# A change to a kernel

A Trainium2 kernel in raw Bass. Each change is traced through the code before it is run; then its result is given, and at the end why.

## The kernel

This version passes the check below. Parts that the changes do not touch are left out, as marked.

~~~python
from contextlib import ExitStack
import concourse.bass as bass
from concourse import mybir
P = 128
F32 = mybir.dt.float32
BF16 = mybir.dt.bfloat16
I32 = mybir.dt.int32
ALU = mybir.AluOpType
ACT = mybir.ActivationFunctionType
AX = mybir.AxisListType
NUM_HEADS = 16
EPS = 1e-5
MASKED = -1e30
LOWEST = -3e38
DMA = 16
def build(nc, x, ctxT, wqT, bq, wkT, bk, wvT, bv, woT, bo, gwT, wupT, wdnT, sgT, suT, sdT, out):
    B, S, D = x.shape
    H = NUM_HEADS
    DK = D // H
    HG = P // 32
    NG = H // HG
    HH = P // DK
    C = D // P
    QT = S // P
    N = B * S
    T = N // P
    E = gwT.shape[1]
    HALF = sgT.shape[1]
    M = HALF // P
    TOP_K = 2
    NT = (TOP_K * N + E * (P - 1)) // P
    NT += 1 - NT % 2
    SCALE = float(DK) ** -0.5
    Q_PART = (0, 0, 1, 1, 0, 2)
    K_PART = (0, 1, 0, 1, 2, 0)
    ROWS = DK * len(Q_PART)
    assert S == 512 and D == 256 and H == 2 * HH and ROWS == 96
    with ExitStack() as ctx:
        def sb(name, shape, dt=F32):
            return ctx.enter_context(nc.sbuf_tensor(name, shape, dt))
        def sem(name):
            return ctx.enter_context(nc.semaphore(name))
        xg = nc.dram_tensor("x_by_slot", (NT * P, D), F32, kind="Internal").ap()
        yg = nc.dram_tensor("y_by_slot", (NT * P, D), F32, kind="Internal").ap()
        A = ctx.enter_context(nc.psum_tensor("set_a", [P, 4, 512], F32))
        Bk = ctx.enter_context(nc.psum_tensor("set_b", [P, 4, 512], F32))
        pv_bank = Bk[:, 3, :]
        xs_all = sb("x_res", [P, T, D])
        wdn = sb("w_down", [P, M, E * D])
        wsg = sb("w_sg", [P, C, HALF])
        wsu = sb("w_su", [P, C, HALF])
        wsd = sb("w_sd", [P, M, D])
        gw = sb("gate_w", [P, C, E])
        ident = sb("ident", [P, P])
        identb = sb("identb", [P, P], BF16)
# ... lines 56 to 69 left out
        KB = 256
        REGION = 140 * KB
        region = sb("region", [P, REGION])
        used = [0]
        def part(words, restart=False):
            if restart:
                used[0] = 0
            lo = used[0]
            used[0] += words
            assert used[0] <= REGION, used[0] / KB
            return region[:, lo:lo + words]
        xnT = part(C * N).rearrange("p (c n) -> p c n", c=C)
# ... lines 82 to 93 left out
        mrows = part(S // 2).bitcast(BF16)
        vaug = part(QT * H * 32).rearrange("p (k h w) -> p k h w", k=QT, h=H)
        oT = part(NG * S).rearrange("p (g n) -> p g n", g=NG)
        attn = part(QT * D).rearrange("p (k d) -> p k d", k=QT)
        attnT = part(C * S).rearrange("p (c n) -> p c n", c=C)
        cV = part(C * S).rearrange("p (c n) -> p c n", c=C)
        wq = part(C * D).rearrange("p (c n) -> p c n", c=C)
        wk = part(C * D).rearrange("p (c n) -> p c n", c=C)
        wv = part(C * D).rearrange("p (c n) -> p c n", c=C)
        wo = part(C * D).rearrange("p (c n) -> p c n", c=C)
        bv_bc = part(D)
        bo_bc = part(D)
        rc = part(QT * H).rearrange("p (k h) -> p k h", k=QT)
        bqc = part(2)
        bkc = part(2)
        xs = [attn, attnT.rearrange("p c (k d) -> p (c k) d", d=D)]
        zeros = oT[:, 3, 0:D]
        xn2 = part(T * D, restart=True).rearrange("p (t d) -> p t d", t=T)
        xn2T = part(C * N).rearrange("p (c n) -> p c n", c=C)
        wup = part(C * E * 2 * HALF).rearrange("p (c n) -> p c n", c=C)
        sg = part(M * S).rearrange("p (m n) -> p m n", m=M)
        hT = part(M * S).rearrange("p (m n) -> p m n", m=M)
        TE = T * E
        def te():
            return part(TE).rearrange("p (t e) -> p t e", e=E)
        lg, io, io8, oh1, oh2, ra, rb, rslot = (te() for _ in range(8))
        selb = part(TE // 2).bitcast(BF16).rearrange("p (t e) -> p t e", e=E)
        m1, m2, i1, i2, dl, ex, sm = (part(T) for _ in range(7))
        k128 = part(E * T).rearrange("p (e k) -> p e k", e=E)
        upto = part(E * E).rearrange("p (a b) -> p a b", a=E)
        tot, tiles_of, ends, base = (part(E) for _ in range(4))
        ee = part(E * E).rearrange("p (a b) -> p a b", a=E)
# ... lines 126 to 135 left out
        NYB = 4
        yb = part(NYB * TOP_K * D).rearrange("p (a k d) -> p a k d", a=NYB, k=TOP_K)
        ld_x = [sem(f"ld_x{b}") for b in range(B)]
        ld_qk, ld_ctx0, ld_ctx, ld_v, ld_o, ld_cv, ld_moe, ld_up = (sem(n) for n in
            ("ld_qk", "ld_ctx0", "ld_ctx", "ld_v", "ld_o", "ld_cv", "ld_moe", "ld_up"))
        zero_ready, xg_zeroed = sem("zero_ready"), sem("xg_zeroed")
        consts, pads, fills = sem("consts"), sem("pads"), sem("fills")
        st_done, ln_step, std_ready, xs_ready = sem("st_done"), sem("ln_step"), sem("std_ready"), sem("xs_ready")
        mean_done, kept, xnT_ready = sem("mean_done"), sem("kept"), sem("xnT_ready")
# ... lines 145 to 150 left out
        pv_full, pv_free = sem("pv_full"), sem("pv_free")
# ... lines 152 to 155 left out
        rconsts, scattered = sem("rconsts"), sem("scattered")
        s_up, s_sg, s_h, s_y, s_yfree = (sem(n) for n in ("s_up", "s_sg", "s_h", "s_y", "s_yfree"))
        e_in = [sem("e_in0"), sem("e_in1")]
        e_out = [sem("e_out0"), sem("e_out1")]
# ... lines 160 to 163 left out
        def heads_in_pair(k):
            return max(2, min(HG, 1024 // ((k + 1) * P)) & ~1)
        def heads_in_bank(k):
            return 1 if k < 2 else min(HG, 512 // (S - k * P))
        R_JOBS = [(k, h, heads_in_pair(k)) for k in range(QT - 1, -1, -1) for h in range(0, HG, heads_in_pair(k))]
        A_GRP = len(R_JOBS)
        A_PRO = 3 + 2 * A_GRP
        A_PER = NG * A_GRP + 2 + 2 + 1 + 1
        A_ALL = A_PRO + B * A_PER - 2 * A_GRP - 3
        S_JOBS = [(k, h, heads_in_bank(k)) for k in range(QT) for h in range(0, HG, heads_in_bank(k))]
        S_N = len(S_JOBS)
        B_SLOT = S_N + 1
        SLOT = [("R", 0), ("R", 1), ("PV", 0), ("R", 2), ("PV", 1),
                ("S", 0), ("R", 3), ("S", 1), ("R", 4), ("S", 2), ("S", 3), ("R", 5), ("S", 4), ("S", 5),
                ("S", 6), ("S", 7), ("PV", 2), ("PV", 3), ("S", 8), ("MAX", 0), ("S", 9), ("S", 10)]
        MAX_AT = 9
        assert [n for kind, n in SLOT if kind == "R"] == list(range(A_GRP))
        assert [n for kind, n in SLOT if kind == "S"] == list(range(S_N))
        A_TILES = [range(i, min(i + 3, C * QT)) for i in range(0, C * QT, 3)]
        NA = len(A_TILES)
        B_GRP0 = B + 1
        B_ATT = B_GRP0 + B_SLOT
        B_PER = NG * B_SLOT + NA
        B_LAST = B_ATT + B * B_PER - B_SLOT - 1 - NA
        B_LN2 = [B_LAST, B_LAST + C, B_LAST + 2 * C + NA, B_LAST + 3 * C + NA]
        assert B == 4
        assert A_PER % 2 == 0 and B_PER % 3 == 0 and B_SLOT % 3 == 0
        def bank(par):
            return Bk[:, (par - B) % 3, :]
        def pair(bank_set, n):
            return bank_set[:, n % 2 * 2:n % 2 * 2 + 2, :]
        block = ctx.enter_context(nc.Block())
        @block.sync
        def _(sp):
            x_t = x.rearrange("b (k p) d -> b p k d", p=P)
            def load_x(b):
                sp.dma_start(xs_all[:, b * QT:(b + 1) * QT, :], x_t[b]).then_inc(ld_x[b], DMA)
            def load_ctx(b, done):
                sp.dma_start(cT[:, :, b * S:(b + 1) * S],
                             ctxT[b].rearrange("(c p) n -> p c n", p=P)[:, :, 0:S]).then_inc(done, DMA)
            load_x(0)
            for w, w_dram in ((wq, wqT), (wk, wkT)):
                sp.dma_start(w, w_dram.rearrange("(c p) n -> p c n", p=P)).then_inc(ld_qk, DMA)
            sp.dma_start(bqc, bq).then_inc(ld_qk, DMA)
            sp.dma_start(bkc, bk).then_inc(ld_qk, DMA)
# ... lines 209 to 215 left out
                load_ctx(b, ld_ctx)
            sp.dma_start(wo, woT.rearrange("(c p) n -> p c n", p=P)).then_inc(ld_o, DMA)
            sp.dma_start(bo_bc, bo.partition_broadcast(P)).then_inc(ld_o, DMA)
            def stack(half, u):
                for a, (dst, order) in enumerate(((qstack, Q_PART), (kstack, K_PART))):
                    sp.wait_ge(parts_ready, 2 * u + a + 1)
                    for j, part_of in enumerate(order):
                        sp.dma_start(dst[DK * j:DK * (j + 1), half, :, :],
                                     parts[:, a, part_of, :]).then_inc(rows_in[half], DMA)
            def max_rows(g, n):
                sp.wait_ge(b_free, n + 1)
                h = g % 2 * HG
                sp.dma_start(qstack[ROWS:ROWS + 3, g // 2, h:h + HG, :], mrows[0:3 * HG, :]).then_inc(max_in, DMA)
            stack(0, 0)
            stack(1, 1)
            sp.wait_ge(fills, 2)
            sp.dma_start(xg.rearrange("(t p) d -> p t d", p=P),
                         zeros.rearrange("p (o d) -> p o d", o=1).to_broadcast([P, NT, D])).then_inc(xg_zeroed, DMA)
            sp.dma_start(wsg[:], sgT.rearrange("(c p) n -> p c n", p=P)).then_inc(ld_moe, DMA)
            sp.dma_start(wsu[:], suT.rearrange("(c p) n -> p c n", p=P)).then_inc(ld_moe, DMA)
            sp.dma_start(wsd[:], sdT.rearrange("(c p) n -> p c n", p=P)).then_inc(ld_moe, DMA)
            sp.dma_start(gw[:], gwT.rearrange("(c p) n -> p c n", p=P)).then_inc(ld_moe, DMA)
            max_rows(0, B_GRP0 - 1)
            for m in range(M):
                sp.dma_start(wdn[:, m, :], wdnT[m * P:(m + 1) * P]).then_inc(ld_moe, DMA)
            def batch(b, final):
                n_b = B_ATT + b * B_PER
                if not final:
                    sp.wait_ge(a_full, A_PRO + b * A_PER - 1)
                    sp.dma_start(cV, ctxT[bass.ds(b + 1, 1)].rearrange("o (c p) n -> p (o c) n", p=P)[:, :, 0:S]
                                 ).then_inc(ld_cv, DMA)
                max_rows(2, n_b + MAX_AT)
                if not final:
                    sp.wait_ge(b_full, n_b + B_SLOT)
                    stack(0, 2 * b + 2)
                max_rows(3, n_b + B_SLOT + MAX_AT)
                if not final:
                    max_rows(0, n_b + 2 * B_SLOT + MAX_AT)
                    sp.wait_ge(b_full, n_b + 3 * B_SLOT)
                    stack(1, 2 * b + 3)
                    max_rows(1, n_b + 3 * B_SLOT + MAX_AT)
            max_rows(1, B_GRP0 + MAX_AT)
            with sp.Fori(0, B - 1) as b:
                batch(b, False)
            batch(B - 1, True)
            sp.wait_ge(a_free, A_ALL)
            for c in range(C):
                sp.dma_start(wup[:, c, :], wupT[c * P:(c + 1) * P]).then_inc(ld_up, DMA)
            xg_t = xg.rearrange("(t p) d -> t p d", p=P)
            yg_t = yg.rearrange("(t p) d -> t p d", p=P)
            sp.wait_ge(scattered, DMA * TOP_K * T)
            for a in range(2):
                sp.dma_start(e_x[:, a, :], xg_t[a]).then_inc(e_in[a], DMA)
            for t in range(2, 5):
                sp.wait_ge(e_xt, t - 1)
                sp.dma_start(e_x[:, t % 2, :], xg_t[t]).then_inc(e_in[t % 2], DMA)
            with sp.Fori(0, (NT - 5) // 2) as i:
                for a in (1, 0):
                    t = 2 * i + (1 if a else 2)
                    sp.wait_ge(e_xt, t + 3)
                    sp.dma_start(e_x[:, a, :], xg[bass.ds((t + 4) * P, P), :]).then_inc(e_in[a], DMA)
                    sp.wait_ge(e_yr, t + 1)
                    sp.dma_start(yg[bass.ds((t - 1) * P, P), :], e_y[:, 1 - a, :]).then_inc(e_out[1 - a], DMA)
            for t in range(NT - 5, NT):
                sp.wait_ge(e_yr, t + 2)
# ... lines 281 to 287 left out
        def _(pool):
            g = nc.gpsimd
            g.memset(ident[:], 0.0).then_inc(pads, 1)
            pool.wait_ge(pads, 1)
            g.affine_select(out=ident[:], in_=ident[:], compare_op=ALU.not_equal, fill=1.0, base=0,
                            pattern=[[-1, P]], channel_multiplier=1).then_inc(consts, 1)
# ... lines 294 to 296 left out
            g.memset(onesb[:], 1.0).then_inc(pads, 1)
            pool.wait_ge(pads, 5)
            g.affine_select(out=identb[:], in_=identb[:], compare_op=ALU.not_equal, fill=1.0, base=0,
                            pattern=[[-1, P]], channel_multiplier=1).then_inc(consts, 1)
            g.affine_select(out=maskb[:], in_=maskb[:], compare_op=ALU.is_ge, fill=MASKED, base=0,
                            pattern=[[-1, P]], channel_multiplier=1).then_inc(consts, 1)
            g.affine_select(out=beforeb[:], in_=beforeb[:], compare_op=ALU.is_ge, fill=1.0, base=0,
                            pattern=[[-1, P]], channel_multiplier=1).then_inc(consts, 1)
            pool.wait_ge(consts, 4)
            g.memset(kstack[ROWS:P], 1.0).then_inc(fills, 1)
            pool.wait_ge(fills, 1)
            g.memset(zeros, 0.0).then_inc(fills, 1)
            g.memset(vaug, 1.0).then_inc(fills, 1)
            g.memset(credit[:, 0:1], 0.0).then_inc(s_yfree, 1)
            g.memset(credit[:, 1:2], 0.0).then_inc(e_yr, 1)
            g.memset(credit[:, 2:3], 0.0).then_inc(e_out[0], DMA)
            g.memset(credit[:, 3:4], 0.0).then_inc(e_out[1], DMA)
            pool.wait_ge(ld_o, DMA * 2)
            pool.wait_ge(xs_ready, B)
            g.tensor_tensor(xs_all[:], xs_all[:],
                            bo_bc.rearrange("p (o d) -> p o d", o=1).to_broadcast([P, T, D]),
                            ALU.add).then_inc(bo_added, 1)
            def mask_group(n, last=False):
                for k in range(QT):
                    jobs = sum(job[0] <= k for job in S_JOBS)
                    pool.wait_ge(b_free, n + jobs + (1 if jobs > MAX_AT and not last else 0))
                    pool.sem_inc(mask_turn)
                    diag = pT[k][:, :, 0:P]
                    g.affine_select(out=diag, in_=diag, compare_op=ALU.is_ge, fill=0.0, base=0,
                                    pattern=[[0, HG], [1, P]], channel_multiplier=-1).then_inc(p_masked, 1)
            mask_group(B_GRP0)
            with pool.Fori(0, B - 1) as b:
                for s in range(NG):
                    mask_group(B_ATT + b * B_PER + s * B_SLOT)
            for s in range(NG - 1):
                mask_group(B_ATT + (B - 1) * B_PER + s * B_SLOT, last=s == NG - 2)
            pool.wait_ge(a_free, A_ALL)
            g.iota(io, [[0, T], [1, E]], base=0, channel_multiplier=0,
                   allow_small_or_imprecise_dtypes=True).then_inc(rconsts, 1)
            g.iota(io8, [[0, T], [1, E]], base=E, channel_multiplier=0,
                   allow_small_or_imprecise_dtypes=True).then_inc(rconsts, 1)
            g.iota(k128, [[0, E], [P, T]], base=0, channel_multiplier=0,
                   allow_small_or_imprecise_dtypes=True).then_inc(rconsts, 1)
            g.iota(tio, [[1, NT], [0, E]], base=0, channel_multiplier=0,
                   allow_small_or_imprecise_dtypes=True).then_inc(rconsts, 1)
            g.memset(upto, 1.0).then_inc(rconsts, 1)
            pool.wait_ge(rconsts, 5)
            g.affine_select(out=upto, in_=upto, compare_op=ALU.is_ge, fill=0.0, base=0,
                            pattern=[[1, E], [-1, E]], channel_multiplier=0).then_inc(rconsts, 1)
            pool.wait_ge(xg_zeroed, DMA)
            pool.wait_ge(slots_ready, TOP_K)
            for t in range(T):
                for k in range(TOP_K):
                    g.indirect_dma_start(xg, bass.IndirectOffsetOnAxis(slots[:, k, t:t + 1], 0),
                                         xn2[:, t, :], None).then_inc(scattered, DMA)
            for a in range(2):
                pool.wait_ge(e_out[a], DMA * ((NT - a + 1) // 2 + 1))
            for t in range(T):
                if t >= NYB:
                    pool.wait_ge(comb2, t - NYB + 1)
                for k in range(TOP_K):
                    g.indirect_dma_start(yb[:, t % NYB, k, :], None, yg,
                                         bass.IndirectOffsetOnAxis(slots[:, k, t:t + 1], 0)
                                         ).then_inc(y_in[t % NYB], DMA)
        @block.tensor
        def _(pe):
            mm, tr = nc.tensor.matmul, nc.tensor.transpose
            def ln_transposes(b, rows):
                for c in range(C):
                    for j in range(QT):
                        last = tr(Bk[:, 2 * (b % 2) + c, j * P:(j + 1) * P], rows(j, c), ident[:])
                last.then_inc(b_full, 1)
            def rowmax_scores(g, j, n, par):
                pe.wait_ge(a_free, n - 1)
                k, h0, heads = R_JOBS[j]
                w = (k + 1) * P
                in_bank = heads // 2 if k else HG
                for i in range(heads):
                    h = g % 2 * HG + h0 + i
                    dst = pair(A, par)[:, i // in_bank, i % in_bank * w:(i % in_bank + 1) * w]
                    mm(dst, qstack[0:ROWS, g // 2, h, k * P:w], kstack[0:ROWS, g // 2, h, 0:w],
                       start=True, stop=False)
                    last = mm(dst[:, k * P:w], identb[:], maskb[:], start=False, stop=True)
                last.then_inc(a_full, 1)
            def maxima(n, par, g_count):
                pe.wait_ge(mparts_ready, g_count)
                pe.wait_ge(b_free, n - 2)
                for k in range(QT):
                    last = mm(bank(par)[0:3 * HG, k * P:(k + 1) * P],
                              mparts[:, k].rearrange("p i h -> p (i h)"), identb[:], start=True, stop=True)
                last.then_inc(b_full, 1)
            def scoresT(g, j, n, par):
                pe.wait_ge(b_free, n - 2)
                k, h0, heads = S_JOBS[j]
                w = S - k * P
                for i in range(heads):
                    h = g % 2 * HG + h0 + i
                    last = mm(bank(par)[:, i * w:(i + 1) * w], kstack[0:ROWS + 3, g // 2, h, k * P:(k + 1) * P],
                              qstack[0:ROWS + 3, g // 2, h, k * P:S], start=True, stop=True)
                last.then_inc(b_full, 1)
            def probs_v(g, count, k):
                if k == 0:
                    pe.wait_ge(pv_free, count)
                pe.wait_ge(p_masked, count * QT + k + 1)
                for h in range(HG):
                    last = mm(pv_bank[32 * h:32 * h + 32, k * P:S], vaug[:, k, HG * g + h, :],
                              pT[k][:, h, :], start=k == 0, stop=k == QT - 1, tile_position=(0, 32 * h))
                if k == QT - 1:
                    last.then_inc(pv_full, 1)
            def project_v(n, par, b, src=cV):
                pe.wait_ge(a_free, n - 1)
                if src is cV:
                    pe.wait_ge(ld_cv, DMA * b)
                for k in range(QT):
                    for c in range(C):
                        last = mm(pair(A, par)[:, k // 2, (k % 2) * D:(k % 2 + 1) * D],
                                  src[:, c, k * P:(k + 1) * P], wv[:, c, :], start=c == 0, stop=c == C - 1)
                last.then_inc(a_full, 1)
            def project(par, a, half, b):
                w, src = ((wq, xnT), (wk, cT))[a]
                for c in range(C):
                    last = mm(pair(A, par)[:, a, :], w[:, c, half * P:(half + 1) * P],
                              src[:, c, bass.ds(b * S, S)], start=c == 0, stop=c == C - 1)
                return last
            pe.wait_ge(consts, 1)
# ... lines 422 to 436 left out
            pe.wait_ge(consts, 4)
            pe.wait_ge(fills, 3)
            pe.wait_ge(rows_in[0], DMA * 12)
            for j in range(A_GRP):
# ... lines 441 to 468 left out
            def ln2_transposes(b):
                pe.wait_ge(xs_ready, B + b + 1)
                for c in range(C):
                    n = B_LN2[b] + c
                    pe.wait_ge(b_free, n - 2)
                    for j in range(QT):
                        last = tr(bank(n)[:, j * P:(j + 1) * P], xn2[:, b * QT + j, c * P:(c + 1) * P], ident[:])
                    last.then_inc(b_full, 1)
            def logits(b):
                if b == 0:
                    pe.wait_ge(ld_moe, DMA * (4 + M))
                pe.wait_ge(b_free, B_LN2[b] + C)
                for t in range(b * QT, (b + 1) * QT):
                    for c in range(C):
                        last = mm(pv_bank[:, t * E:(t + 1) * E], xn2T[:, c, t * P:(t + 1) * P], gw[:, c, :],
                                  start=c == 0, stop=c == C - 1)
                return last
            def batch(b, final):
                n_a, par_a = A_PRO + b * A_PER, A_PRO
                n_b, par_b = B_ATT + b * B_PER, B_ATT
                count = b * NG
                def next_half(half):
                    def projection(n, par):
                        pe.wait_ge(a_free, n - 1)
                        project(par, 0, half, b + 1)
                        project(par, 1, half, b + 1).then_inc(a_full, 1)
                    return None if final else projection
                for g in range(1, NG):
                    wait_rows = ((rows_in[1], DMA * 12 * (b + 1)) if g == 1 else
                                 (rows_in[0], DMA * 12 * (b + 2)) if g == 3 and not final else None)
                    projection = next_half(g // 2) if g != 2 else None
# ... lines 500 to 516 left out
                for i in range(2):
                    pe.wait_ge(a_free, n_a - 1)
                    for k in range(2):
                        for g in range(NG):
                            q = 2 * i + k
                            last = tr(pair(A, par_a)[:, k, g * P:(g + 1) * P], oT[:, g, q * P:(q + 1) * P], ident[:])
                    last.then_inc(a_full, 1)
                    n_a, par_a = n_a + 1, par_a + 1
                if not final:
                    project_v(n_a, par_a, b + 1)
                    n_a, par_a = n_a + 1, par_a + 1
                else:
                    ln2_transposes(1)
                    n_b, par_b = n_b + C, par_b + C
                pe.wait_ge(a_free, n_a - (0 if final else 1))
                for tiles in A_TILES:
                    pe.wait_ge(b_free, n_b - 2)
# ... lines 534 to 537 left out
                    n_b, par_b = n_b + 1, par_b + 1
                if final:
                    ln2_transposes(2)
                pe.wait_ge(a_free, n_a - 1)
# ... lines 542 to 546 left out
                last.then_inc(a_full, 1)
                if not final:
                    pe.wait_ge(a_free, n_a)
            with pe.Fori(0, B - 1) as b:
# ... lines 551 to 557 left out
            def shared_up(b, lo=0, hi=M):
                for m in range(lo, hi):
                    for w, dst in zip((wsg, wsu), gu[m]):
                        for c in range(C):
                            last = mm(dst, w[:, c, m * P:(m + 1) * P], xn2T[:, c, bass.ds(b * S, S)],
                                      start=c == 0, stop=c == C - 1)
                    last.then_inc(s_up, 1)
            def shared_down(b):
                pe.wait_ge(s_yfree, b + 1)
                for m in range(M):
                    pe.wait_ge(s_h, b * M + m + 1)
                    for j in range(QT):
                        last = mm(Bk[:, 2 + j // 2, (j % 2) * D:(j % 2 + 1) * D], hT[:, m, j * P:(j + 1) * P],
                                  wsd[:, m, :], start=m == 0 and j % 2 == 0, stop=m == M - 1,
                                  skip_group_check=True)
                last.then_inc(s_y, 1)
            pe.wait_ge(a_free, A_ALL)
            pe.wait_ge(b_free, B_LN2[B - 1] + C)
            shared_up(0, 0, 1)
            pe.wait_ge(sel_ready, 1)
            rank = Bk[:, 2, 0:TE].rearrange("p (t e) -> p t e", e=E)
            mm(rank, beforeb[:], selb, start=True, stop=False, skip_group_check=True)
            for s in range(1, T):
                mm(rank[:, s:T, :], onesb[:], selb[:, 0:T - s, :], start=False, stop=s == T - 1,
                   skip_group_check=True)
            for t in range(T):
                last = mm(Bk[:, 3, 0:E], onesb[:], selb[:, t, :], start=t == 0, stop=t == T - 1)
            last.then_inc(rank_full, 1)
            shared_up(0, 1)
            pe.wait_ge(slots_ready, TOP_K)
            shared_down(0)
            for b in range(1, B // 2):
                shared_up(b)
                shared_down(b)
            def rows_t(a):
                for c in range(C):
                    last = tr(Bk[:, 0, c * P:(c + 1) * P], e_x[:, a, c * P:(c + 1) * P], ident[:])
                last.then_inc(e_xt, 1)
            def expert(t):
                return pe.value_load(expert_of[0:1, bass.ds(t, 1)], min_val=0, max_val=E - 1)
            def up(t, a, e):
                pe.wait_ge(e_xTr, t + 1)
                for i in range(2):
                    for c in range(C):
                        last = mm(A[:, 2 * a + i, 0:HALF], e_xT[:, a, c, :],
                                  wup[:, c, bass.ds(e * (2 * HALF) + i * HALF, HALF)],
                                  start=c == 0, stop=c == C - 1)
                last.then_inc(e_up, 1)
            def hidden_t(t, a):
                pe.wait_ge(e_hr, t + 1)
                for m in range(M):
                    last = tr(Bk[:, 1, m * P:(m + 1) * P], e_h[:, a, m * P:(m + 1) * P], ident[:])
                last.then_inc(e_ht, 1)
            def down(t, a, e):
                pe.wait_ge(e_hTr, t + 1)
                pe.wait_ge(e_yr, t + 1)
                for m in range(M):
                    last = mm(Bk[:, 2, 0:D], e_hT[:, a, m, :], wdn[:, m, bass.ds(e * D, D)],
                              start=m == 0, stop=m == M - 1)
                last.then_inc(e_yf, 1)
            pe.wait_ge(s_yfree, B // 2 + 1)
            pe.wait_ge(ld_up, DMA * C)
            pe.wait_ge(kept, 1)
            pe.wait_ge(e_in[0], DMA)
            rows_t(0)
            pe.wait_ge(e_in[1], DMA)
            pe.wait_ge(e_xTr, 1)
            rows_t(1)
            up(0, 0, expert(0))
            up(1, 1, expert(1))
            hidden_t(0, 0)
            pe.wait_ge(e_in[0], 2 * DMA)
            rows_t(0)
            up(2, 0, expert(2))
            with pe.Fori(0, (NT - 3) // 2) as i:
                t = 2 * i + 1
# ... lines 634 to 642 left out
                hidden_t(t + 1, 0)
                pe.wait_ge(e_in[0], DMA * (i + 3))
                rows_t(0)
                down(t, 1, e_down)
                up(t + 3, 0, e_up_)
            e_last = [expert(t) for t in range(NT - 3, NT)]
            pe.wait_ge(e_hTr, NT - 2)
            hidden_t(NT - 2, 1)
            down(NT - 3, 0, e_last[0])
            pe.wait_ge(e_hTr, NT - 1)
            hidden_t(NT - 1, 0)
            down(NT - 2, 1, e_last[1])
            down(NT - 1, 0, e_last[2])
            pe.wait_ge(e_hTr, NT)
            pe.wait_ge(e_yr, NT + 1)
            for b in range(B // 2, B):
                shared_up(b)
                shared_down(b)
        @block.scalar
        def _(act):
            copy = lambda o, i: nc.scalar.activation(o, i, ACT.Copy)
            def deviations(i, lo, hi):
                act.wait_ge(ln_step, 5 * (i + 1))
                nc.scalar.activation(std[:, lo:hi], st_a[:, lo:hi], ACT.Sqrt).then_inc(std_ready, 1)
            deviations(0, 0, QT)
            def part1(u, n, w):
                if w is not None:
                    act.wait_ge(*w)
                for a in range(2):
                    act.wait_ge(*((val_ready, u + 1), (a_free, n + 1))[a])
                    copy(parts[:, a, 0, :], val[:, a, :]).then_inc(part1_ready, 1)
            def part2(u):
                for a in range(2):
                    act.wait_ge(rem_ready, 2 * u + a + 1)
                    copy(parts[:, a, 1, :], rem[:, a, :]).then_inc(part2_ready, 1)
# ... lines 678 to 686 left out
            def max_rows(n, par):
                act.wait_ge(b_full, n + 1)
                copy(mrows[0:3 * HG, :], bank(par)[0:3 * HG, :]).then_inc(b_free, 1)
            def exps(n, par, pv=None, rows=True):
                for j, (k, h, heads) in enumerate(S_JOBS):
                    if pv and j == MAX_AT:
                        p_v(*pv)
                    if rows and j == MAX_AT:
                        max_rows(n, par)
                        n, par = n + 1, par + 1
                    act.wait_ge(b_full, n + 1)
                    nc.scalar.activation(pT[k][:, h:h + heads, :], bank(par)[:, 0:heads * (S - k * P)],
                                         ACT.Exp).then_inc(b_free, 1)
                    n, par = n + 1, par + 1
                return n, par
            def ln2_copies(b):
                for c in range(C):
                    n = B_LN2[b] + c
                    act.wait_ge(b_full, n + 1)
                    copy(xn2T[:, c, b * S:(b + 1) * S], bank(n)).then_inc(b_free, 1)
            def p_v(g, count):
                act.wait_ge(pv_full, count + 1)
                copy(oT[:, g, :], pv_bank).then_inc(pv_free, 1)
            def batch(b, final):
                n, par = B_ATT + b * B_PER, B_ATT
                n_a = A_PRO + b * A_PER
                count = b * NG
                for g in range(1, NG):
                    if g != 2 and not final:
                        u, job = (2 * b + 2, n_a) if g == 1 else (2 * b + 3, n_a + 2 * A_GRP + 1)
                        part1(u, job, (rows_in[1], DMA * 12 * (b + 1)) if g == 1 else
                              (rows_in[0], DMA * 12 * (b + 2)))
                        part2(u)
                    n, par = exps(n, par, (g - 1, count + g - 1), not (final and g == NG - 1))
                if final:
                    deviations(2, 0, T - QT)
                    p_v(NG - 1, count + NG - 1)
                    ln2_copies(0)
                    ln2_copies(1)
                    n, par = n + 2 * C, par + 2 * C
                else:
                    n, par = exps(n, par, (NG - 1, count + NG - 1))
                for tiles in A_TILES:
                    act.wait_ge(b_full, n + 1)
                    w = len(tiles) * P
                    copy(attnT.rearrange("p c n -> p (c n)")[:, tiles[0] * P:tiles[0] * P + w],
                         bank(par)[:, 0:w]).then_inc(b_free, 1)
                    n, par = n + 1, par + 1
            max_rows(B, B)
            exps(B_GRP0, B_GRP0)
            with act.Fori(0, B - 1) as b:
                batch(b, False)
            batch(B - 1, True)
            ln2_copies(2)
            deviations(3, T - QT, T)
            ln2_copies(3)
            act.wait_ge(d_ready, 1)
            nc.scalar.activation(ex, dl, ACT.Exp).then_inc(ex_ready, 1)
            gate = [A[:, 0, :], A[:, 2, :], Bk[:, 0, :]]
            def shared_silu(b):
                for m in range(M):
                    act.wait_ge(s_up, b * M + m + 1)
                    nc.scalar.activation(sg[:, m, :], gate[m], ACT.Silu).then_inc(s_sg, 1)
            for b in range(B // 2):
                shared_silu(b)
            def rows_t(t, a):
                act.wait_ge(e_xt, t + 1)
                copy(e_xT[:, a], Bk[:, 0, 0:C * P].rearrange("p (c n) -> p c n", c=C)).then_inc(e_xTr, 1)
            def silu(t, a):
                act.wait_ge(e_up, t + 1)
                nc.scalar.activation(e_sg[:, a, :], A[:, 2 * a, 0:HALF], ACT.Silu).then_inc(e_sgr, 1)
            def hidden_t(t, a):
                act.wait_ge(e_ht, t + 1)
                copy(e_hT[:, a], Bk[:, 1, 0:M * P].rearrange("p (c n) -> p c n", c=M)).then_inc(e_hTr, 1)
            rows_t(0, 0)
            rows_t(1, 1)
            silu(0, 0)
            silu(1, 1)
            hidden_t(0, 0)
            rows_t(2, 0)
            silu(2, 0)
            with act.Fori(0, (NT - 3) // 2) as i:
                t = 2 * i + 1
                hidden_t(t, 1)
                rows_t(t + 2, 1)
                silu(t + 2, 1)
                hidden_t(t + 1, 0)
                rows_t(t + 3, 0)
                silu(t + 3, 0)
            hidden_t(NT - 2, 1)
            hidden_t(NT - 1, 0)
            for b in range(B // 2, B):
                shared_silu(b)
        @block.vector
        def _(dve):
            v = nc.vector
            def moments(i, lo, hi, seen):
                me, mo, qe, qo = (stats[:, lo:hi, k] for k in (1, 4, 2, 5))
                mean_, a, c = mean[:, lo:hi], st_a[:, lo:hi], st_c[:, lo:hi]
                dve.wait_ge(st_done, seen)
                v.tensor_tensor(mean_, me, mo, ALU.add).then_inc(ln_step, 1)
                v.tensor_tensor(c, qe, qo, ALU.add).then_inc(ln_step, 1)
                v.tensor_tensor(a, me, mo, ALU.subtract).then_inc(ln_step, 1)
                dve.wait_ge(ln_step, 5 * i + 3)
                v.scalar_tensor_tensor(out=a, in0=a, scalar=0.25, in1=a, op0=ALU.mult,
                                       op1=ALU.mult).then_inc(ln_step, 1)
                v.tensor_scalar(mean_, mean_, 0.5, None, ALU.mult).then_inc(mean_done, 1)
# ... lines 794 to 800 left out
            def normalised(b, dst):
                for j in range(QT):
                    t = b * QT + j
                    last = v.tensor_scalar(dst(j), xs_all[:, bass.ds(t, 1), :], mean[:, bass.ds(t, 1)],
                                           rstd[:, bass.ds(t, 1)], ALU.subtract, ALU.mult)
                return last
            def statistics(b):
                dve.wait_ge(ld_x[b], DMA)
                for j in range(QT):
                    v.bn_stats(stats[:, b * QT + j, :], xs_all[:, b * QT + j, :]).then_inc(st_done, 1)
            def values(n, half, par):
                dve.wait_ge(a_full, n + 1)
                for a, (bias, scale) in enumerate(((bqc, SCALE), (bkc, 1.0))):
                    last = v.tensor_scalar(val[:, a, :], pair(A, par)[:, a, :], bias[:, half:half + 1], scale,
                                           ALU.add, ALU.mult)
                    last.then_inc(a_free if a else val_ready, 1)
            def remainders(u):
                for a in range(2):
                    dve.wait_ge(part1_ready, 2 * u + a + 1)
                    v.tensor_tensor(rem[:, a, :], val[:, a, :], parts[:, a, 0, :], ALU.subtract).then_inc(rem_ready, 1)
            def part3(u):
                for a in range(2):
                    dve.wait_ge(part2_ready, 2 * u + a + 1)
                    last = v.tensor_tensor(parts[:, a, 2, :], rem[:, a, :], parts[:, a, 1, :], ALU.subtract)
                    last.then_inc(parts_ready, 1)
# ... lines 826 to 833 left out
            def add_v(n, par):
                dve.wait_ge(a_full, n + 1)
                vv = pair(A, par).rearrange("p a (k h i) -> p (a k) h i", k=2, h=H)
                bb = bv_bc.rearrange("p (o h i) -> p o h i", o=1, h=H).to_broadcast([P, QT, H, DK])
                v.tensor_tensor(vaug[:, :, :, 0:DK], vv, bb, ALU.add).then_inc(a_free, 1)
            dve.wait_ge(fills, 3)
            dve.wait_ge(ld_v, DMA * 2)
            add_v(2, 2)
# ... lines 842 to 848 left out
            def rowmax(j, n, par):
                k, h, heads = R_JOBS[j]
                dve.wait_ge(a_full, n + 1)
                if k:
                    src = pair(A, par)[:, :, 0:heads // 2 * (k + 1) * P].rearrange("p a (h n) -> p a h n",
                                                                                 h=heads // 2)
                    dst = mneg[:, k, h:h + heads].rearrange("p (a h) -> p a h", a=2)
                else:
                    src = pair(A, par)[:, 0, :].rearrange("p (h n) -> p h n", h=HG)
                    dst = mneg[:, k, :]
                v.tensor_reduce(dst, src, AX.X, ALU.max, negate=True).then_inc(a_free, 1)
            def max_parts(n, g_count):
                dve.wait_ge(a_free, n)
                s0 = (g_count - 1) * 3
                v.tensor_copy(mparts[:, :, 0, :], mneg).then_inc(mpart_step, 1)
                dve.wait_ge(mpart_step, s0 + 1)
                v.tensor_tensor(mrem, mneg, mparts[:, :, 0, :], ALU.subtract).then_inc(mpart_step, 1)
                dve.wait_ge(mpart_step, s0 + 2)
                v.tensor_copy(mparts[:, :, 1, :], mrem).then_inc(mpart_step, 1)
                dve.wait_ge(mpart_step, s0 + 3)
                v.tensor_tensor(mparts[:, :, 2, :], mrem, mparts[:, :, 1, :], ALU.subtract).then_inc(mparts_ready, 1)
            for g in range(2):
# ... lines 871 to 877 left out
                max_parts(3 + (g + 1) * A_GRP, g + 1)
            def batch(b, final):
                n, par = A_PRO + b * A_PER, A_PRO
                for g in range(1, NG + 1):
                    splits = g in (1, 3) and not final
                    if final and g >= NG - 1:
                        break
                    u = 2 * b + 2 + g // 2
                    for j in range(A_GRP):
                        if splits and j == 0:
                            values(n, g // 2, par)
                            n, par = n + 1, par + 1
                        rowmax(j, n, par)
                        n, par = n + 1, par + 1
                        if splits and j == 0:
                            remainders(u)
                        if splits and j == 3:
                            part3(u)
                    max_parts(n, b * NG + g + 2)
                if final:
                    moments(2, 0, T - QT, 2 * T - QT)
                    normalised(0, ln2_row(0)).then_inc(xs_ready, 1)
                    normalised(1, ln2_row(1)).then_inc(xs_ready, 1)
                for i in range(2):
                    dve.wait_ge(a_full, n + 1)
                    o = pair(A, par).rearrange("p k (h w) -> p k h w", w=32)
                    rci = rc[:, 2 * i:2 * i + 2, :]
                    v.reciprocal(rci, o[:, :, :, DK]).then_inc(rc_ready, 1)
                    dve.wait_ge(rc_ready, 2 * b + i + 1)
                    v.tensor_tensor(attn[:, 2 * i:2 * i + 2, :].rearrange("p k (h i) -> p k h i", h=H),
                                    o[:, :, :, 0:DK],
                                    rci.rearrange("p k (h o) -> p k h o", o=1).to_broadcast([P, 2, H, DK]),
                                    ALU.mult).then_inc(a_free, 1)
                    n, par = n + 1, par + 1
                if not final:
                    add_v(n, par)
                    n, par = n + 1, par + 1
                if final:
                    normalised(2, ln2_row(2)).then_inc(xs_ready, 1)
                dve.wait_ge(a_full, n + 1)
                rows = xs_all[:, bass.ds(b * QT, QT), :]
                v.tensor_tensor(rows, pair(A, par).rearrange("p a (k d) -> p (a k) d", k=2), rows,
                                ALU.add).then_inc(a_free, 1)
                dve.wait_ge(a_free, n + 1)
                for j in range(QT):
                    v.bn_stats(stats[:, bass.ds(b * QT + j, 1), :],
                               xs_all[:, bass.ds(b * QT + j, 1), :]).then_inc(st_done, 1)
            def ln2_row(b):
                return lambda j: xn2[:, b * QT + j:b * QT + j + 1, :]
# ... lines 927 to 933 left out
            def link(ins):
                steps[0] += 1
                ins.then_inc(route, 1)
                dve.wait_ge(route, steps[0])
            def over_e(col):
                return col.rearrange("p (t o) -> p t o", o=1).to_broadcast([P, T, E])
            dve.wait_ge(logits_full, 1)
            dve.wait_ge(rconsts, 6)
            link(v.tensor_copy(lg, pv_bank[:, 0:TE].rearrange("p (t e) -> p t e", e=E)))
            def shared_h(b, m):
                dve.wait_ge(s_sg, b * M + m + 1)
                up_ = (A[:, 1, :], A[:, 3, :], Bk[:, 1, :])[m]
                v.tensor_tensor(hT[:, m, :], up_, sg[:, m, :], ALU.mult).then_inc(s_h, 1)
            def shared_y(b):
                dve.wait_ge(s_y, b + 1)
                rows = xs_all[:, bass.ds(b * QT, QT), :]
                v.tensor_tensor(rows, Bk[:, 2:4, :].rearrange("p a (k d) -> p (a k) d", k=2), rows,
                                ALU.add).then_inc(s_yfree, 1)
            link(v.tensor_reduce(m1, lg, AX.X, ALU.max))
            link(v.tensor_tensor(ra, lg, over_e(m1), ALU.is_equal))
# ... lines 954 to 965 left out
            link(v.tensor_copy(tot, Bk[:, 3, 0:E]))
            link(v.tensor_tensor(k128, tot.rearrange("p (e o) -> p e o", o=1).to_broadcast([P, E, T]), k128,
                                 ALU.is_gt))
            link(v.tensor_reduce(tiles_of, k128, AX.X, ALU.add))
            link(v.tensor_tensor(ee, tiles_of.rearrange("p (o e) -> p o e", o=1).to_broadcast([P, E, E]), upto,
                                 ALU.mult))
            link(v.tensor_reduce(ends, ee, AX.X, ALU.add))
            link(v.tensor_tensor(base, ends, tiles_of, ALU.subtract))
            link(v.scalar_tensor_tensor(
                out=rslot, in0=base.rearrange("p (o e) -> p o e", o=1).to_broadcast([P, T, E]), scalar=float(P),
                in1=Bk[:, 2, 0:TE].rearrange("p (t e) -> p t e", e=E), op0=ALU.mult, op1=ALU.add))
            link(v.tensor_tensor(tcmp, ends.rearrange("p (o e) -> p o e", o=1).to_broadcast([P, NT, E]), tio,
                                 ALU.is_le))
            link(v.tensor_reduce(tnum, tcmp, AX.X, ALU.add))
            v.tensor_scalar(expert_of[:], tnum, float(E - 1), None, ALU.min).then_inc(kept, 1)
            for k, oh in enumerate((oh1, oh2)):
                link(v.tensor_tensor(oh, oh, rslot, ALU.mult))
                link(v.tensor_reduce(slotf[:, k, :], oh, AX.X, ALU.add))
                v.tensor_copy(slots[:, k, :], slotf[:, k, :]).then_inc(slots_ready, 1)
            dve.wait_ge(ex_ready, 1)
            link(v.tensor_scalar(sm, ex, 1.0, None, ALU.add))
            link(v.reciprocal(wts[:, 0, :], sm))
            link(v.tensor_tensor(wts[:, 1, :], ex, wts[:, 0, :], ALU.mult))
            for b in range(B // 2):
                for m in range(M):
                    shared_h(b, m)
                shared_y(b)
            def hidden(t, a):
                dve.wait_ge(e_sgr, t + 1)
                v.tensor_tensor(e_h[:, a, :], A[:, 2 * a + 1, 0:HALF], e_sg[:, a, :], ALU.mult).then_inc(e_hr, 1)
            def result(t, a, i):
                dve.wait_ge(e_yf, t + 1)
                dve.wait_ge(e_out[a], DMA * (i + 1))
                v.tensor_copy(e_y[:, a, :], Bk[:, 2, 0:D]).then_inc(e_yr, 1)
            hidden(0, 0)
            hidden(1, 1)
            hidden(2, 0)
            with dve.Fori(0, (NT - 3) // 2) as i:
                t = 2 * i + 1
                result(t - 1, 0, i)
                hidden(t + 2, 1)
                result(t, 1, i)
                hidden(t + 3, 0)
            result(NT - 3, 0, (NT - 3) // 2)
            result(NT - 2, 1, (NT - 3) // 2)
            result(NT - 1, 0, (NT - 1) // 2)
            def combine(t):
                dve.wait_ge(y_in[t % NYB], DMA * TOP_K * (t // NYB + 1))
                row = xs_all[:, t, :]
                v.scalar_tensor_tensor(out=row, in0=yb[:, t % NYB, 0, :], scalar=wts[:, 0, t:t + 1], in1=row,
                                       op0=ALU.mult, op1=ALU.add).then_inc(comb1, 1)
                dve.wait_ge(comb1, t + 1)
                v.scalar_tensor_tensor(out=row, in0=yb[:, t % NYB, 1, :], scalar=wts[:, 1, t:t + 1], in1=row,
                                       op0=ALU.mult, op1=ALU.add).then_inc(comb2, 1)
            t = 0
            for b in range(B // 2, B):
                for m in range(M):
                    shared_h(b, m)
                    combine(t)
                    t += 1
                shared_y(b)
                combine(t)
                t += 1
            dve.wait_ge(s_yfree, B + 1)
            for t in range(t, T):
                combine(t)
def kernel(x, ctx_1024, L0_xattn_Wq, L0_xattn_bq, L0_xattn_Wk, L0_xattn_bk, L0_xattn_Wv, L0_xattn_bv,
           L0_xattn_Wo, L0_xattn_bo, L0_ffn_gate_w, L0_ffn_w_up, L0_ffn_w_down, L0_ffn_sg_gate,
           L0_ffn_sg_up, L0_ffn_sg_down):
    import numpy as np
    import concourse.bacc as bacc
    from concourse.bass_utils import run_bass_kernel_spmd
    def by_half(a):
        return np.transpose(np.reshape(a, (-1, 2, NUM_HEADS // 2, a.shape[-1] // NUM_HEADS)),
                            (0, 1, 3, 2)).reshape(-1, a.shape[-1])
    arrays = {
        "x": x,
        "ctxT": np.transpose(ctx_1024, (0, 2, 1)),
# ... lines 1044 to 1046 left out
        "woT": np.transpose(L0_xattn_Wo), "bo": L0_xattn_bo,
        "gwT": np.transpose(L0_ffn_gate_w),
        "wupT": np.transpose(L0_ffn_w_up, (2, 0, 1)).reshape(L0_ffn_w_up.shape[2], -1),
        "wdnT": np.transpose(L0_ffn_w_down, (2, 0, 1)).reshape(L0_ffn_w_down.shape[2], -1),
        "sgT": np.transpose(L0_ffn_sg_gate),
        "suT": np.transpose(L0_ffn_sg_up),
        "sdT": np.transpose(L0_ffn_sg_down),
    }
    arrays = {k: np.ascontiguousarray(v) for k, v in arrays.items()}
    nc = bacc.Bacc("TRN2", target_bir_lowering=False, num_devices=1)
    aps = {k: nc.dram_tensor(f"in_{k}", a.shape, mybir.dt.from_np(a.dtype), kind="ExternalInput").ap()
           for k, a in arrays.items()}
    out = nc.dram_tensor("out", x.shape, mybir.dt.from_np(np.dtype(x.dtype)), kind="ExternalOutput").ap()
# ... lines 1060 to 1063 left out
~~~

## The check

Each version is built for the chip and then run in the instruction-level simulator with its race detector on. The run must end, and the outputs must be finite and agree with the reference within bounds. A version can fail by a data race, a semaphore race, a deadlock, NaN or inf, wrong values, a read of memory that it has not written, or a refusal by the build. The simulator fills memory that was never written with NaN and refuses most reads of bytes that still belong to an earlier tile.

## Change 1, to the kernel above

~~~diff
--- before.py
+++ after.py
@@ -30,6 +30,9 @@
     TOP_K = 2
     NT = (TOP_K * N + E * (P - 1)) // P
     NT += 1 - NT % 2
+    N_SHARED_1 = B - 1
+    Z = NT // (4 * (B - 1) + 1)
+    assert NT == Z * (4 * (B - 1) + 1) and M == B - 1
     SCALE = float(DK) ** -0.5
     Q_PART = (0, 0, 1, 1, 0, 2)
     K_PART = (0, 1, 0, 1, 2, 0)
@@ -106,8 +109,8 @@
         rc = part(QT * H).rearrange("p (k h) -> p k h", k=QT)
         bqc = part(2)
         bkc = part(2)
+        zeros = part(D)
         xs = [attn, attnT.rearrange("p c (k d) -> p (c k) d", d=D)]
-        zeros = oT[:, 3, 0:D]
         xn2 = part(T * D, restart=True).rearrange("p (t d) -> p t d", t=T)
         xn2T = part(C * N).rearrange("p (c n) -> p c n", c=C)
         wup = part(C * E * 2 * HALF).rearrange("p (c n) -> p c n", c=C)
@@ -228,16 +231,11 @@
                 sp.dma_start(qstack[ROWS:ROWS + 3, g // 2, h:h + HG, :], mrows[0:3 * HG, :]).then_inc(max_in, DMA)
             stack(0, 0)
             stack(1, 1)
-            sp.wait_ge(fills, 2)
-            sp.dma_start(xg.rearrange("(t p) d -> p t d", p=P),
-                         zeros.rearrange("p (o d) -> p o d", o=1).to_broadcast([P, NT, D])).then_inc(xg_zeroed, DMA)
-            sp.dma_start(wsg[:], sgT.rearrange("(c p) n -> p c n", p=P)).then_inc(ld_moe, DMA)
-            sp.dma_start(wsu[:], suT.rearrange("(c p) n -> p c n", p=P)).then_inc(ld_moe, DMA)
-            sp.dma_start(wsd[:], sdT.rearrange("(c p) n -> p c n", p=P)).then_inc(ld_moe, DMA)
-            sp.dma_start(gw[:], gwT.rearrange("(c p) n -> p c n", p=P)).then_inc(ld_moe, DMA)
+            def zero_rows(piece):
+                sp.dma_start(xg[bass.ds(piece * Z * P, Z * P), :].rearrange("(t p) d -> p t d", p=P),
+                             zeros.rearrange("p (o d) -> p o d", o=1).to_broadcast([P, Z, D])
+                             ).then_inc(xg_zeroed, DMA)
             max_rows(0, B_GRP0 - 1)
-            for m in range(M):
-                sp.dma_start(wdn[:, m, :], wdnT[m * P:(m + 1) * P]).then_inc(ld_moe, DMA)
             def batch(b, final):
                 n_b = B_ATT + b * B_PER
                 if not final:
@@ -246,14 +244,25 @@
                                  ).then_inc(ld_cv, DMA)
                 max_rows(2, n_b + MAX_AT)
                 if not final:
+                    zero_rows(4 * b + 1)
                     sp.wait_ge(b_full, n_b + B_SLOT)
                     stack(0, 2 * b + 2)
                 max_rows(3, n_b + B_SLOT + MAX_AT)
-                if not final:
+                if final:
+                    for w, w_dram in ((wsg, sgT), (wsu, suT), (wsd, sdT), (gw, gwT)):
+                        sp.dma_start(w[:], w_dram.rearrange("(c p) n -> p c n", p=P)).then_inc(ld_moe, DMA)
+                else:
+                    zero_rows(4 * b + 2)
+                    zero_rows(4 * b + 3)
                     max_rows(0, n_b + 2 * B_SLOT + MAX_AT)
+                    zero_rows(4 * b + 4)
                     sp.wait_ge(b_full, n_b + 3 * B_SLOT)
                     stack(1, 2 * b + 3)
                     max_rows(1, n_b + 3 * B_SLOT + MAX_AT)
+                    sp.dma_start(wdn[:, bass.ds(b, 1), :], wdnT[bass.ds(b * P, P)].rearrange("p (o n) -> p o n", o=1)
+                                 ).then_inc(ld_moe, DMA)
+            sp.wait_ge(fills, 2)
+            zero_rows(0)
             max_rows(1, B_GRP0 + MAX_AT)
             with sp.Fori(0, B - 1) as b:
                 batch(b, False)
@@ -343,7 +352,7 @@
             pool.wait_ge(rconsts, 5)
             g.affine_select(out=upto, in_=upto, compare_op=ALU.is_ge, fill=0.0, base=0,
                             pattern=[[1, E], [-1, E]], channel_multiplier=0).then_inc(rconsts, 1)
-            pool.wait_ge(xg_zeroed, DMA)
+            pool.wait_ge(xg_zeroed, DMA * (NT // Z))
             pool.wait_ge(slots_ready, TOP_K)
             for t in range(T):
                 for k in range(TOP_K):
@@ -586,7 +595,7 @@
             shared_up(0, 1)
             pe.wait_ge(slots_ready, TOP_K)
             shared_down(0)
-            for b in range(1, B // 2):
+            for b in range(1, N_SHARED_1):
                 shared_up(b)
                 shared_down(b)
             def rows_t(a):
@@ -615,7 +624,7 @@
                     last = mm(Bk[:, 2, 0:D], e_hT[:, a, m, :], wdn[:, m, bass.ds(e * D, D)],
                               start=m == 0, stop=m == M - 1)
                 last.then_inc(e_yf, 1)
-            pe.wait_ge(s_yfree, B // 2 + 1)
+            pe.wait_ge(s_yfree, N_SHARED_1 + 1)
             pe.wait_ge(ld_up, DMA * C)
             pe.wait_ge(kept, 1)
             pe.wait_ge(e_in[0], DMA)
@@ -655,7 +664,7 @@
             down(NT - 1, 0, e_last[2])
             pe.wait_ge(e_hTr, NT)
             pe.wait_ge(e_yr, NT + 1)
-            for b in range(B // 2, B):
+            for b in range(N_SHARED_1, B):
                 shared_up(b)
                 shared_down(b)
         @block.scalar
@@ -747,7 +756,7 @@
                 for m in range(M):
                     act.wait_ge(s_up, b * M + m + 1)
                     nc.scalar.activation(sg[:, m, :], gate[m], ACT.Silu).then_inc(s_sg, 1)
-            for b in range(B // 2):
+            for b in range(N_SHARED_1):
                 shared_silu(b)
             def rows_t(t, a):
                 act.wait_ge(e_xt, t + 1)
@@ -775,7 +784,7 @@
                 silu(t + 3, 0)
             hidden_t(NT - 2, 1)
             hidden_t(NT - 1, 0)
-            for b in range(B // 2, B):
+            for b in range(N_SHARED_1, B):
                 shared_silu(b)
         @block.vector
         def _(dve):
@@ -986,7 +995,7 @@
             link(v.tensor_scalar(sm, ex, 1.0, None, ALU.add))
             link(v.reciprocal(wts[:, 0, :], sm))
             link(v.tensor_tensor(wts[:, 1, :], ex, wts[:, 0, :], ALU.mult))
-            for b in range(B // 2):
+            for b in range(N_SHARED_1):
                 for m in range(M):
                     shared_h(b, m)
                 shared_y(b)
@@ -1018,14 +1027,13 @@
                 v.scalar_tensor_tensor(out=row, in0=yb[:, t % NYB, 1, :], scalar=wts[:, 1, t:t + 1], in1=row,
                                        op0=ALU.mult, op1=ALU.add).then_inc(comb2, 1)
             t = 0
-            for b in range(B // 2, B):
+            for b in range(N_SHARED_1, B):
                 for m in range(M):
                     shared_h(b, m)
                     combine(t)
-                    t += 1
+                    combine(t + 1)
+                    t += 2
                 shared_y(b)
-                combine(t)
-                t += 1
             dve.wait_ge(s_yfree, B + 1)
             for t in range(t, T):
                 combine(t)
~~~

### Trace

1. The hunks in the diff's order.
 - Constants: `N_SHARED_1 = B - 1`, `Z = NT // (4 * (B - 1) + 1)`, and an assert on NT and M.
 - `zeros` moves from `oT[:, 3, 0:D]` to its own `part(D)`, the last item of the attention layout.
 - SP prologue: the single zeroing DMA, four MoE weight loads and the `wdn` loop go away; `zero_rows(piece)` appears.
 - SP batch: four `zero_rows` and one `wdn` slice per non-final trip; four weight loads in the final batch. Before the loop: `fills` wait and `zero_rows(0)`.
 - Pool: the `xg_zeroed` wait becomes `DMA * (NT // Z)`.
 - PE, ACT, DVE: the shared-expert split moves from `B // 2` to `N_SHARED_1`; `s_yfree` wait changes too.
 - DVE: two `combine` calls per m in the last shared batch, none after `shared_y`.

2. Does the assert hold? T is 16 and N is 2048. `gate` has three entries indexed by m, so M = 3 fits B - 1 = 3. With E = 8, NT = (4096 + 1016) // 128 = 39, already odd, and 39 = 3 * 13, so Z = 3. E itself comes from the input shape, not printed; 8 fits the constant exactly.

3. Is there room for 256 more words? REGION is 35840 words. Lines 82 to 93 are left out, so the total cannot be formed. The printed tail from `mrows` to `bkc` is 256+2048+2048+1024+1024+1024+2048+512+64+4 = 10052 words, plus xnT 4096. The growth is 1 KiB. An assert in `part` would refuse an overflow; this stays a small unresolved risk.

4. Who writes `zeros` before the first read? `g.memset(zeros, 0.0).then_inc(fills, 1)` comes after `pool.wait_ge(fills, 1)`, and SP has `sp.wait_ge(fills, 2)` before `zero_rows(0)`. The second increment is the zeros memset, the third vaug's; ACT/DVE/Pool queues are FIFO per the Trainium skill's PSUM page, and both memsets give each core its work in the same order. Later pieces follow on SP. `max_rows(0, ...)` now precedes the wait but does not read `zeros`.

5. Did anyone depend on the memset of `oT[:, 3, 0:D]`? `p_v` copies all 128 partitions and 512 columns of `pv_bank` into `oT[:, g, :]` for g = 0..3 before the PE transposes of each batch. No read of oT depends on the old zeros. The new home also removes the overlap between a late zeroing DMA and the ACT write of oT[:, 3], which matters because zeroing now runs through batch 2.

6. Can the second layout overwrite `zeros` while piece 12 is in flight? The second layout begins xn2 0..4096, xn2T to 8192, wup (2*8*768 = 12288) to 20480, sg and hT to 23552, eight te tiles to 24576, then small routing tiles. `zeros` is the last piece of the attention layout, after everything there. The exact offset is hidden. Writes before the scatter are those low ones; `e_x` loads wait for `scattered`, and the gathers into `yb` follow the expert stage, both behind Pool's full `xg_zeroed` wait. Only tiles of lines 126 to 135 written earlier could matter, and they sit just above 25000 words. With xnT, cT, two stacks, pT, val, rem and parts ahead of the 10052-word tail, `zeros` lies well above that. No overlap is shown.

7. Do the pieces cover xg once? Piece 0 outside the loop. Trip b=0: 1,2,3,4. b=1: 5..8. b=2: 9..12. Rows of piece p are 384p to 384p+383; piece 12 ends at 4991 = 39*128-1. Shapes: destination `[P, 3, 256]`, source broadcast `[P, 3, 256]`. Thirteen DMAs give 208, and Pool waits DMA * (39 // 3) = 208, the full total, so no partial mix of increments can meet it. Pieces are disjoint, so their own order is free. Scatter follows the wait.

8. Are `ld_moe` increments complete? Loop: `wdn[:, bass.ds(b, 1), :]` for b = 0, 1, 2 loads rows b*128; three DMAs. Final: wsg, wsu, wsd, gw; four. The PE wait is `DMA * (4 + M)` = 112 = 7 * 16. All targets are separate `sb` tensors with no earlier reader. Destination `[P, 1, 2048]` matches the source with `o=1`. The register offset moves along the free axis only, so partitions still come from dim 0.

9. Could the late weight loads deadlock? The final loads sit behind `max_rows(3, n_b + B_SLOT + MAX_AT)`, which waits for a B slot of group 2 or 3. `logits(0)` waits `B_LN2[b] + C`, with B_LN2[0] = B_LAST after all attention slots. The slot SP waits for does not need logits. The trip's other additions contain no wait, so SP's waits keep their sequence.

10. Shared phase one, b = 0, 1, 2. `s_yfree` starts at 1 by the credit memset. shared_down(0) needs 1, (1) needs 2, (2) needs 3; `shared_y(0..2)` raises it to 4. The expert phase waits `N_SHARED_1 + 1` = 4, so Bk 2:4 is read out before `down`. For b=2, is gate bank A0 free? shared_down(1) waited s_h up to 6, each increment coming after DVE read the up bank and sg, and after ACT read the gate bank. hT of b=1 has been read by PE before shared_up(2) signals.

11. Is xn2T for batch 2 ready? PE waited `b_free` at `B_LN2[B - 1] + C`, behind the copies of all four batches. s_up, s_sg and s_h counts b*M+m+1 run to 9 in phase one on all three engines, then 10..12 for b = 3.

12. Phase two, b = 3. DVE: shared_h(3,0), combine 0, 1; shared_h(3,1), combine 2, 3; shared_h(3,2), combine 4, 5; shared_y(3). Then `wait_ge(s_yfree, B + 1)` = 5 is met by 1 + 4, and combines 6..15 run. Does any combine touch rows whose shared result is missing or unordered? Rows 0..5 are batches 0 and 1, ordered by the PE wait for 4 and the chain e_up, e_sgr back to DVE. Rows 12..15 come after the wait for 5.

13. Gather buffers: Pool at t=4 waits comb2 >= 1, met by combine(0); t=5 waits 2. Combine order is still 0..15, so `y_in` counts hold; at t=5 the wait is 64 on y_in[1]. Pool's gathers for t = 0 to 3 depend on `e_out`, not on shared batch 3, so combine(0) cannot block PE in a cycle. The final out stores are in lines 281 to 287, left out; comb2's order is unchanged.

14. Weighing. Counts, coverage and bank reuse close. The riskiest new access is the zeroing of xg in thirteen pieces from a long-lived source, closed by `pool.wait_ge(xg_zeroed, DMA * (NT // Z))`. What remains is the hidden region total and a possible unseen `xg_zeroed` wait. The expectation is that the version passes.

Verdict before the run: it passes the check (chance of passing: 86 in 100).

### Result

The version passed the check.

## Why change 1 passed

A near version failed with a data race:

~~~text
RaceCondition: Single-core race (core 0)
WRITE(region) without proper synchronization with prior op READ(region) that updates xg_zeroed to 80, but this WRITE only waited on xg_zeroed >= 32. The prior op is SDMA packets on HWDGE queue of SP (qSPDynamicHW) engines 0,1,2,3,4,5,6,7,8,9,10,11,12,13,14,15 (#62 on engine 0).
[cut]
~~~

From that version to this one:

~~~diff
--- before.py
+++ after.py
@@ -110,6 +110,6 @@
         bqc = part(2)
         bkc = part(2)
+        zeros = part(D)
         xs = [attn, attnT.rearrange("p c (k d) -> p (c k) d", d=D)]
-        zeros = oT[:, 3, 0:D]
         xn2 = part(T * D, restart=True).rearrange("p (t d) -> p t d", t=T)
         xn2T = part(C * N).rearrange("p (c n) -> p c n", c=C)
~~~

The easiest place to break is the source of the zeroing. The passing kernel read `zeros` in one DMA issued before the batch loop. Now `zero_rows` reads it thirteen times, the last in trip b = 2, while `copy(oT[:, g, :], pv_bank)` rewrites `oT[:, 3]` once per batch. The line `zeros = part(D)` gives the source words that no printed attention-phase write touches after the memset.

The near version differs only there, with `zeros = oT[:, 3, 0:D]`. Its message has a DMA READ of `region` that brings `xg_zeroed` to 80 = 5 * 16, which is piece 4, issued late in trip 0. The WRITE is ordered only after 32, pieces 0 and 1. The likely WRITE is `p_v` for g = 3; the message does not name it. The 32 likely comes through `stack(0, 2 * b + 2)`, issued after piece 1 and awaited through `rows_in[0]`, by ACT itself in `part1` for g = 3. The same chain likely protected the single early DMA of the passing kernel.

The rule comes from the message: a write must be ordered after the earlier read's completion. Beyond the race, later pieces would have copied attention output instead of zeros (not run). Pool's `DMA * (NT // Z)` = 208 covers all thirteen pieces before the scatter.

On a chip. No chip run of this version is shown, and a pass in the simulator leaves that open.

The trace in hindsight. The forecast was right. Step 5 decided it: it saw that the new home removes the overlap with the ACT write of oT[:, 3], with zeroing running through batch 2. It did not work out which wait covers which piece. Step 14 credits Pool's wait as the closing line; that orders the scatter, while the near version's race is closed by `zeros = part(D)`. Step 3 rested on hidden sizes, and the build settles that the region has room. Step 6 placed `zeros` by guess; the run reports no race there, and printed lines offer a firmer close: piece 12 is issued before `stack(1, 2 * b + 3)` of b = 2, whose `rows_in[1]` the final batch awaits.

To carry over. When one early DMA is split into pieces issued through a loop, check that its source stays unwritten until the last piece completes; a source borrowed from a buffer that the loop rewrites is safe only while each piece is ordered before the rewrite.
